# A change to a kernel

A Trainium2 kernel in raw Bass. Each change is traced through the code before it is run; then its result is given, and at the end why.

## The inputs

From the reference program:

~~~python
kernel_name = 'mk_cond_seq_d4_seqx_r4_7ec04a'
~~~

The reference program's inputs, by name, type and shape:

~~~text
x: float32 [4, 512, 256]
condB_gatescore: float32 [4]
itok_B_0_15: int32 [4]
itok_B_0_7: int32 [4]
itok_B_34_63: int32 [4]
fside_Bx16xSxS_0: float32 [4, 16, 512, 512]
mask_Bx1xSxS_bk0: bool [4, 1, 512, 512]
L0_cond_Wq: float32 [256, 256]
L0_cond_bq: float32 [256]
L0_cond_Wk: float32 [256, 256]
L0_cond_bk: float32 [256]
L0_cond_Wv: float32 [256, 256]
L0_cond_bv: float32 [256]
L0_cond_Wo: float32 [256, 256]
L0_cond_bo: float32 [256]
L0_cond_W1: float32 [256, 1024]
L0_cond_b1: float32 [1024]
L0_cond_W2: float32 [1024, 256]
L0_cond_b2: float32 [256]
L0_cond_gamma1: float32 [256]
L0_cond_beta1: float32 [256]
L0_cond_gamma2: float32 [256]
L0_cond_beta2: float32 [256]
L1_cond_down_W: float32 [64, 256]
L1_cond_down_b: float32 [64]
L1_cond_up_W: float32 [256, 64]
L1_cond_up_b: float32 [256]
L1_cond_expert_W: float32 [16, 64, 64]
L1_cond_expert_b: float32 [16, 64]
L1_cond_domain_emb: float32 [16, 64]
L1_cond_ln_gamma: float32 [256]
L1_cond_ln_beta: float32 [256]
L2_cond_Wi: float32 [8, 256, 1024]
L2_cond_bi: float32 [8, 1024]
L2_cond_Wo: float32 [8, 1024, 256]
L2_cond_bo: float32 [8, 256]
L2_cond_gamma: float32 [8, 256]
L2_cond_beta: float32 [8, 256]
L3_cond_W_ada: float32 [256, 512]
L3_cond_b_ada: float32 [512]
L3_cond_Wq: float32 [256, 256]
L3_cond_bq: float32 [256]
L3_cond_Wk: float32 [256, 256]
L3_cond_bk: float32 [256]
L3_cond_Wv: float32 [256, 256]
L3_cond_bv: float32 [256]
L3_cond_Wo: float32 [256, 256]
L3_cond_bo: float32 [256]
L3_cond_W1: float32 [256, 1024]
L3_cond_b1: float32 [1024]
L3_cond_W2: float32 [1024, 256]
L3_cond_b2: float32 [256]
L3_cond_g2: float32 [256]
L3_cond_beta2: float32 [256]
~~~

## The kernel

This version passes the check below. Parts that the changes do not touch are left out, as marked.

~~~python
from contextlib import ExitStack
import concourse.bass as bass
from concourse import mybir
P = 128
B, S, D, F = 4, 512, 256, 1024
H, DH = 16, 16
NT = S // P
ND = D // P
NF = F // P
A = 64
E16, E8 = 16, 8
GH = 4
HH = H // 2
UNITS = H * NT
QUADS = UNITS // GH
BATCH = 4 * GH
BATCHES = UNITS // BATCH
PT_RING = 8
ROW_RING = 32
BIAS_RING = 6
# ... lines 21 to 35 left out
PI_LIMIT = 3.1415925
ROUND = 12582912.0
RSQRT_MAGIC = 1597463007.0
# ... lines 39 to 44 stand in the diff
BIAS_AT = 3
VEC_LAG = 3
SUM_AT = 17
# ... lines 48 to 52 left out
SLOTS = 4
RSQRT_STEPS = 4 + 3 * 3
def at(tick, engine, step, *args):
    EVENTS.append((tick, engine, step, args))
# ... lines 57 to 89 left out
def plan_ffn(t, s, f):
    for j, (dt, da) in enumerate(zip((0, 0, 1, 3, 4, 5, 7, 8), (1, 1, 1, 5, 5, 5, 8, 8))):
        at(t + dt, "pe", "hidden", s, f, j)
        at(t + da, "a", "gelu", s, f, j)
    for i in range(NT):
# ... lines 95 to 100 stand in the diff
        at(t + i + 1, "v", "residual", s, l, i)
def qkv0(t, s):
    plan_turn(t, s, 0)
# ... lines 104 to 125 left out
def block3(t, s):
# ... lines 127 to 129 left out
def norm(k):
    return lambda t, s: plan_norm(t, s, k)
STACKS_AT = [(-6, 5)] + [(-28, 4)] * 2 + [(-7, 4)] + [(-28, 4)] * 3 + [(-7, 4)]
BESIDE = [
    [(0, norm(0), 1), (6, qkv0, 1), (24, norm(0), 2)],
    [(11, qkv0, 2), (12, norm(1), 0), (23, block0, 0), (48, norm(3), 0), (55, block2, 0), (72, norm(4), 0)],
    [(21, block0, 1), (15, norm(1), 1), (22, norm(5), 0), (46, qkv3, 0), (47, norm(3), 1), (58, block2, 1),
     (54, norm(0), 3), (76, norm(4), 1)],
    [(15, qkv0, 3), (19, norm(1), 2), (27, block0, 2), (28, norm(5), 1), (52, norm(3), 2)],
    [(11, qkv3, 1), (12, norm(6), 0), (23, block2, 2), (40, block3, 0), (41, norm(4), 2), (48, norm(5), 2)],
# ... lines 140 to 148 stand in the diff
plan_norm(-20, 0, 0)
at(-14, "v", "setup_scale")
qkv0(-14, 0)
# ... lines 152 to 155 left out
at(22, "v", "setup_weights")
for _a, _stages in enumerate(BESIDE):
    if _a:
# ... lines 159 to 170 stand in the diff
            at(last_tick("pe", "hidden", s0, f0) + 1, "sp", "w1", s, f)
            at(last_tick("pe", "ff_out", s0, f0) + 1, "sp", "w2", s, f)
        else:
            at(0, "sp", "w1", s, f)
            at(0, "sp", "w2", s, f)
    at(1, "sp", "expert", 0)
    at(24, "sp", "rows", 0)
    at(25, "sp", "bias_first")
    for s in range(1, B):
        at(last_tick("a", "expert", s - 1) + 1, "sp", "expert", s)
# ... lines 181 to 184 left out
def dense_steps(engine):
    steps = {}
    for t, e, step, args in EVENTS:
        if e == engine:
            steps.setdefault(t, []).append((step, args))
    return steps
def order(engine, step, key):
    found = sorted(((t, n, key(args)) for n, (t, e, st, args) in enumerate(EVENTS) if e == engine and st == step),
                   key=lambda x: x[:2])
    out = {}
    for _, _, k in found:
# ... lines 196 to 212 stand in the diff
        kind = "v" if e[0] == "v" else e
        cost = {"v": V_LOAD, "a": A_LOAD}.get(kind, {}).get(step, 0)
        load[kind, t] = load.get((kind, t), 0) + cost
    sides, v, a = [], 0.0, 0.0
    for U in range(ALL_UNITS):
        t = U + VEC_LAG
        n = 4 if ATTENTIONS[min(t, ALL_UNITS - 1) // UNITS][1] else (min(t, ALL_UNITS - 1) // (2 * GH) % NT + 1)
        biased = ATTENTIONS[min(t, ALL_UNITS - 1) // UNITS][1]
        v = 0.75 * v + (8 if biased else 1 + 1.4 * n) + sum(load.get(("v", t + d), 0) for d in (-1, 0)) / 2
# ... lines 222 to 236 left out
def build(nc, T, out):
    with ExitStack() as ctx:
# ... lines 239 to 242 left out
        ident = sb("ident", [P, P])
# ... lines 244 to 252 left out
        b2 = [sb(f"b2_{l}", [P, D]) for l in range(2)]
        b1 = [sb(f"b1_{l}", [P, NF]) for l in range(3)]
        norm_w = [sb(f"norm_w{l}", [P, 4]) for l in range(3)]
        w1 = sb("w1", [P, ND, F])
# ... lines 257 to 268 left out
        xy = [sb(f"xy{i}", [P, NT, D]) for i in range(B)]
        x1 = sb("x1", [P, NT, D])
        h = sb("h", [P, NT, D])
        hT = sb("hT", [P, ND, S])
# ... lines 273 to 276 left out
        gT = sb("gT", [P, NF, S])
        bias = sb("bias", [P, BIAS_RING, 2, S])
# ... lines 279 to 285 left out
        spread = sb("spread", [P, 2 * P])
        ctxn = sb("ctxn", [P, ND, S])
        parts = [gT[:, 0:6, :].rearrange("p n t -> p (n t)").bitcast(BF16)[:, 3 * S * i:3 * S * (i + 1)]
                 .rearrange("p (n t) -> p n t", t=S) for i in range(4)]
        rest = [gT[:, 6 + i, :] for i in range(2)]
        aT = gT[0:A, 0, :]
        eT = sb("eT", [A + 1, S])
        stats = sb("stats", [P, NT, 6])
# ... lines 294 to 308 left out
        bank = [ctx.enter_context(nc.psum_tensor(f"bank{i}", [P, S], F32)) for i in range(8)]
        score_bank, turn_bank, ctx_bank, dense_bank = bank[0:2], bank[2:4], bank[4], bank[5:8]
# ... lines 311 to 318 left out
        x_in = [sem(f"x_in{s}") for s in range(B)]
# ... lines 320 to 323 left out
        w1_in = sem("w1_in")
# ... lines 325 to 327 left out
        tok = [sem(f"tok{k}") for k in range(6)]
        t_psum = sem("t_psum")
        hT_a = sem("hT_a")
        hT_v = sem("hT_v")
# ... lines 332 to 350 left out
        ctx_norm = sem("ctx_norm")
        wo_psum = sem("wo_psum")
        wo_done = sem("wo_done")
        f1_psum = sem("f1_psum")
        g_done = sem("g_done")
        f2_psum = sem("f2_psum")
        ff_done = sem("ff_done")
        res_pool = sem("res_pool")
# ... lines 359 to 363 left out
        stored = sem("stored")
        ctx.enter_context(nc.allow_non_contiguous_dma(reason="vectors of a few hundred elements, features on the partitions"))
        block = ctx.enter_context(nc.Block())
        def unit(U):
# ... lines 368 to 386 stand in the diff
            _, _, _, t, _, _, hd, _ = unit(UNITS * a + n % (UNITS // 2) * 2)
            src = T["fside_Bx16xSxS_0"][ATTENTIONS[a][0], hd:hd + 3:2, t * P:(t + 1) * P, :]
            eng.dma_start(bias[:, n % BIAS_RING, :, :], src.rearrange("h p k -> p h k")).then_inc(bias_in[n % BIAS_RING], 16)
        def stack(eng, s, l, c):
            a, hs = ATT[s, l], slice(c * HH, (c + 1) * HH)
            eng.wait_ge(parts_out[2 * c], 16 * PARTS_Q * (a + 1))
            eng.wait_ge(parts_out[2 * c + 1], 16 * PARTS_K * (a + 1))
            if a:
                eng.wait_ge(s_psum, UNITS * (a - 1) + UNITS // 2 * (c + 1))
            for r, k, q0, k0 in STACK:
                rows = slice(r * DH, (r + k) * DH)
                eng.dma_start(qs[rows, hs, :],
                              q_dram[hs, q0:q0 + k].rearrange("h p d t -> (p d) h t")).then_inc(stack_in[c], 16)
                eng.dma_start(ks[rows, hs, :],
                              k_dram[hs, k0:k0 + k].rearrange("h p d t -> (p d) h t")).then_inc(stack_in[c], 16)
        @block.sync
        def _(sp):
            sp.dma_start(xy[0][:], T["x"][0].rearrange("(t p) d -> p t d", p=P)).then_inc(x_in[0], 16)
            sp.dma_start(norm_w[0][:, 0:2], T["L0_cond_gamma1"].rearrange("(c p) -> p c", p=P)).then_inc(load_a, 16)
            sp.dma_start(norm_w[0][:, 2:4], T["L0_cond_beta1"].rearrange("(c p) -> p c", p=P)).then_inc(load_a, 16)
# ... lines 407 to 413 left out
            sp.dma_start(idx[:, 0:B], T["itok_B_0_15"].unsqueeze(0)).then_inc(load_a, 16)
            sp.dma_start(idx[:, B:2 * B], T["itok_B_0_7"].unsqueeze(0)).then_inc(load_a, 16)
            for s in range(1, B):
                sp.dma_start(xy[s][:], T["x"][s].rearrange("(t p) d -> p t d", p=P)).then_inc(x_in[s], 16)
# ... lines 418 to 422 left out
            def load_w1(s, f):
                n = FFN[s, f]
                if n:
                    sp.wait_ge(f1_psum, NF * n)
                sp.dma_start(w1[:], ffn_source(s, f, 1).rearrange("(c p) n -> p c n", p=P)).then_inc(w1_in, 16)
# ... lines 428 to 432 left out
            def parts_to_dram(s, l, i):
                a, c, is_k = ATT[s, l], i // 2, i % 2
                hs = slice(c * HH, (c + 1) * HH)
                if a:
                    sp.wait_ge(stack_in[c], 96 * a)
                sp.wait_ge(lo_done, 4 * a + i + 1)
                dram, n = (k_dram, PARTS_K) if is_k else (q_dram, PARTS_Q)
# ... lines 440 to 445 stand in the diff
                    load_bias(sp, n)
            def expert(s):
# ... lines 448 to 453 left out
            def rows(s):
                if s:
                    sp.wait_ge(hT_a, TURN[s - 1, 4] + 1)
                    sp.wait_ge(hT_v, TURN[s - 1, 4] + 1)
                else:
                    sp.wait_ge(ada_out, 16)
                e8 = sp.value_load(idx[0:1, B + s:B + s + 1], min_val=0, max_val=E8 - 1)
                sp.dma_start(b1[1][:], T["L2_cond_bi"][bass.ds(e8, 1)].rearrange("a (j p) -> p (a j)", p=P)).then_inc(rows_in, 16)
                for j, name in enumerate(["L2_cond_bo", "L2_cond_gamma", "L2_cond_beta"]):
                    sp.dma_start(l2row[:, j, :], T[name][bass.ds(e8, 1)].rearrange("a d -> (a d)").partition_broadcast(P)).then_inc(rows_in, 16)
# ... lines 464 to 470 stand in the diff
                if 0 <= V < ALL_UNITS and V % 2 == 1 and V // UNITS in BIASED and bias_pair(V) + BIAS_RING < BIAS_PAIRS:
                    sp.wait_ge(pt_psum, V + 1)
# ... lines 473 to 478 stand in the diff
            def const(ins):
                n_const[0] += 1
                ins.then_inc(consts, 1)
                pool.wait_ge(consts, n_const[0])
            const(pool.memset(ident[:], 0.0))
            const(pool.affine_select(out=ident[:], in_=ident[:], compare_op=ALU.not_equal, fill=1.0, base=0,
# ... lines 485 to 528 left out
            pool.tensor_scalar(wq[1][:], wq[1][:], 0.25, None, ALU.mult).then_inc(setup_p, 1)
            pool.wait_ge(setup_p, 2)
            pool.tensor_scalar(bqk[1][:, 0:4:2], bqk[1][:, 0:4:2], 0.25, None, ALU.mult).then_inc(setup_p, 1)
# ... lines 532 to 535 left out
            def res(ins):
                pooled[0] += 1
                ins.then_inc(res_pool, 1)
            def res_landed():
                pool.wait_ge(res_pool, pooled[0])
            def res_l0(s):
                pool.wait_ge(tok[1], NT * NTH[s, 1] + NT)
# ... lines 543 to 547 left out
                res_landed()
            def res_l2(s):
                pool.wait_ge(rows_in, 16 * ROW_LOADS * (s + 1))
                pool.wait_ge(t_psum, TURN[s, 3] + 1)
                for t in range(NT):
                    res(pool.tensor_tensor(xy[s][:, t, :], xy[s][:, t, :], l2row[:, 0, :], ALU.add))
                res_landed()
            def res_l3(s):
                pool.wait_ge(tok[5], NT * NTH[s, 5] + NT)
# ... lines 557 to 562 stand in the diff
            def mask_term(m):
                pool.wait_ge(mask_in[m % 2], 16 * (m // 2 + 1))
                for keys in (slice(0, PIECE), slice(PIECE, S)):
                    pool.tensor_scalar(negmask[:, m % NT, keys], maskraw[:, m % 2, keys], NEG, None, ALU.mult).then_inc(mask_neg, 1)
                pool.wait_ge(mask_neg, 2 * (m + 1))
                if m + 2 < NT * B:
                    mask_load(m + 2)
            def mask_pair(n, t):
                pool.wait_ge(bias_in[n % BIAS_RING], 16 * (n // BIAS_RING + 1))
                for i in range(PIECES):
                    keys = slice(i % 2 * PIECE, (i % 2 + 1) * PIECE)
                    b_n = bias[:, n % BIAS_RING, i // 2, keys]
                    pool.tensor_tensor(b_n, b_n, negmask[:, t, keys], ALU.add).then_inc(masked, 1)
# ... lines 576 to 582 stand in the diff
                    _, _, c, t, e, j, _, _ = unit(V)
                    if c == 0 and e == 0 and j == 0:
                        mask_term(NT * ATTENTIONS[V // UNITS][0] + t)
                    mask_pair(bias_pair(V), t)
                for step, args in steps.get(U, []):
                    do[step](*args)
        @block.scalar
        def _(act):
# ... lines 591 to 601 left out
            def copy(U):
                a, l, c, t, e, j, hd, n = unit(U)
                act.wait_ge(pt_psum, U + 1)
                if U >= PT_RING:
                    act.wait_ge(ctx_psum, (U - PT_RING) // GH + 1)
                act.activation(pT[:, U % PT_RING, 0:n // P, :],
                               turn_bank[U % 2][:, 0:n].rearrange("p (k q) -> p k q", q=P),
                               ACT.Identity).then_inc(pt_a, 1)
            def spread_copy(p):
                act.wait_ge(spread_psum, p + 1)
                if p:
                    act.wait_ge(ctx_norm, p)
                act.activation(spread[:], ctx_bank[:, 2 * P:4 * P], ACT.Identity).then_inc(spread_done, 1)
            def feature_half(s, k):
                act.wait_ge(t_psum, TURN[s, k] + 1)
                w = {0: 0, 1: 1, 5: 2}.get(k)
                if w is None:
                    act.activation(hT[:, 0, :], dense_bank[0][:], ACT.Identity).then_inc(hT_a, 1)
# ... lines 620 to 625 stand in the diff
                if a:
                    act.wait_ge(parts_out[i], 16 * (PARTS_K if i % 2 else PARTS_Q) * a)
                act.activation(parts[i][:, 0, :], dense_bank[QK_BANK[i]][:], ACT.Identity,
                               bias=bqk[l][:, i:i + 1]).then_inc(hi_done, 1)
            def mid(s, l, i):
                act.wait_ge(rest_done, 4 * ATT[s, l] + i + 1)
                act.activation(parts[i][:, 1, :], rest[i % 2], ACT.Identity).then_inc(mid_done, 1)
            def gelu(s, f, j):
                n = FFN[s, f]
                if j == 0:
                    for i in range(4):
                        act.wait_ge(parts_out[i], 16 * (PARTS_K if i % 2 else PARTS_Q) * QKV_BEFORE[s, f])
                if f == 1 and j == 0:
                    act.wait_ge(rows_in, 16 * ROW_LOADS * (s + 1))
# ... lines 640 to 645 stand in the diff
            def expert(s):
                act.wait_ge(ad_psum, 5 * ADAPT[s] + 3)
                act.wait_ge(ad_wt, 2 * ADAPT[s] + 2)
                act.activation(eT[0:A, :], dense_bank[1][0:A, :], ACT.Identity, bias=exp_b[:, 2:3]).then_inc(ad_act, 1)
            def store(s):
                act.wait_ge(ff_done, 2 * FFN[s, 2] + 2)
                act.dma_start(out[s].rearrange("(t p) d -> p t d", p=P), xy[s][:]).then_inc(stored, 16)
            def setup_sin():
                act.wait_ge(setup_v, SETUP_ANGLES)
                act.activation(sin_t[:, 14:16, :], sin_t[:, 12:14, :], ACT.Sin).then_inc(setup_a, 1)
# ... lines 656 to 662 stand in the diff
            for U in range(FIRST, max(LAST + 1, ALL_UNITS + NORM_AT)):
                V = U - ACT_LAG
                if 0 <= V < ALL_UNITS and ON_ACT[V]:
# ... lines 666 to 670 left out
                    spread_copy(V // BATCH)
                if U == 16:
                    act.wait_ge(load_b, 16 * LOADS_B)
# ... lines 674 to 680 stand in the diff
            def step(ins):
                n_setup[0] += 1
                ins.then_inc(setup_v, 1)
# ... lines 684 to 720 left out
            def setup_weights():
# ... lines 722 to 725 left out
                step(v.tensor_copy(down_t[:], dense_bank[1][:, 0:ND * A].rearrange("p (c a) -> p c a", a=A)))
                step(v.tensor_copy(up_t[0:A, :], dense_bank[2][0:A, 0:D]))
                assert n_setup[0] == SETUP_V
            def state(s, k):
                return x1 if k == 1 else xy[s]
            def stats_of(s, k, i):
                if k == 0:
                    v.wait_ge(x_in[s], 16)
                for t in (2 * i, 2 * i + 1):
# ... lines 735 to 748 stand in the diff
                elif i == 2:
                    ins = v.tensor_scalar(bits.bitcast(I32), var.bitcast(I32), 1, None, ALU.logical_shift_right)
                elif i == 3:
                    ins = v.tensor_scalar(guess.bitcast(I32), bits.bitcast(I32), -1.0, RSQRT_MAGIC, ALU.mult, ALU.add)
                elif i % 3 == 1:
                    ins = v.tensor_tensor(sq, guess, guess, ALU.mult)
                elif i % 3 == 2:
                    ins = v.scalar_tensor_tensor(out=bits, in0=sq, scalar=-0.5, in1=var, op0=ALU.mult, op1=ALU.mult)
                else:
                    ins = v.scalar_tensor_tensor(out=guess, in0=bits, scalar=1.5, in1=guess, op0=ALU.add, op1=ALU.mult)
                if i:
                    count[0] += 1
                ins.then_inc(vec, 1)
                chain[0] = count[0]
# ... lines 763 to 765 left out
            def apply(s, k, i):
                v.wait_ge(vec, chain[0])
                if k in (0, 1, 6):
                    for t in (2 * i, 2 * i + 1):
                        v.tensor_scalar(h[:, t, :], state(s, k)[:, t, :], mv[:, t, 0:1], rstd[:, t:t + 1],
                                        ALU.subtract, ALU.mult).then_inc(tok[min(k, 5)], 1)
                else:
# ... lines 773 to 775 left out
                    for t in (2 * i, 2 * i + 1):
                        count[0] += 1
                        v.scalar_tensor_tensor(out=y[:, t, :], in0=y[:, t, :], scalar=mv[:, t, 0:1], in1=norm_rows(k)[0],
                                               op0=ALU.subtract, op1=ALU.mult).then_inc(vec, 1)
            def apply_late(s, k, i):
                y = xy[s]
                v.wait_ge(vec, count[0])
                for t in (2 * i, 2 * i + 1):
                    ins = v.scalar_tensor_tensor(out=y[:, t, :], in0=y[:, t, :], scalar=rstd[:, t:t + 1],
# ... lines 785 to 788 left out
                    else:
                        ins.then_inc(tok[3 if k == 3 else 4], 1)
                if k == 4:
                    v.wait_ge(vec, count[0])
            def feature_half(s, k):
                v.wait_ge(t_psum, TURN[s, k] + 1)
                w = {0: 0, 1: 1, 5: 2}.get(k)
                if w is None:
                    v.tensor_copy(hT[:, 1, :], dense_bank[1][:]).then_inc(hT_v, 1)
# ... lines 798 to 803 stand in the diff
                                       in1=parts[i][:, 0, :], op0=ALU.add, op1=ALU.subtract).then_inc(rest_done, 1)
            def lo(s, l, i):
                v.wait_ge(mid_done, 4 * ATT[s, l] + i + 1)
                v.tensor_tensor(parts[i][:, 2, :], rest[i % 2], parts[i][:, 1, :],
                                ALU.subtract).then_inc(lo_done, 1)
            def values_out(s, l, i):
                a = ATT[s, l]
# ... lines 811 to 813 left out
                for t in (2 * i, 2 * i + 1):
                    v.tensor_tensor(va[a % 2][:, t, :, 0:3:2, :],
                                    dense_bank[V_BANK[i]][:, (t % 2) * D:(t % 2 + 1) * D].rearrange("p (h e d) -> p h e d", e=2, d=DH),
                                    bv[l][:].rearrange("p (h e d) -> p h e d", e=2, d=DH), ALU.add).then_inc(v_done, 1)
            def pairs(psum):
                return psum[:].rearrange("p (t d) -> p t d", d=D)
            def residual(s, l, i):
                v.wait_ge(wo_psum, 2 * ATT[s, l] + i + 1)
                tt = slice(2 * i, 2 * i + 2)
                dst = xy[s] if l else x1
                link(v.tensor_tensor(dst[:, tt, :], pairs(dense_bank[i]), xy[s][:, tt, :], ALU.add))
                v.tensor_tensor(dst[:, tt, :], dst[:, tt, :], bo[l][:].unsqueeze(1).broadcast_to([P, 2, D]),
                                ALU.add).then_inc(wo_done, 1)
# ... lines 827 to 834 stand in the diff
                v.tensor_tensor(dst[:, tt, :], psum, dst[:, tt, :], ALU.add).then_inc(ff_done, 1)
                v.wait_ge(ff_done, 2 * n + i + 1)
                if f == 0:
                    for t in (2 * i, 2 * i + 1):
                        v.scalar_tensor_tensor(out=xy[s][:, t, :], in0=x1[:, t, :], scalar=gate[:, s:s + 1],
                                               in1=xy[s][:, t, :], op0=ALU.mult, op1=ALU.add).then_inc(tok[2], 1)
                        v.wait_ge(tok[2], NT * NTH[s, 2] + t + 1)
            def expert(s):
                v.wait_ge(ad_psum, 5 * ADAPT[s] + 1)
                v.tensor_copy(exp_wt[:], dense_bank[2][0:A, 0:A]).then_inc(ad_wt, 1)
                v.wait_ge(expert_in, 16 * EXPERT_LOADS * (s + 1))
                v.tensor_tensor(exp_b[:, 2:3], exp_b[:, 0:1], exp_b[:, 1:2], ALU.add).then_inc(ad_wt, 1)
            def up_add(s, i):
                v.wait_ge(ad_psum, 5 * ADAPT[s] + 4 + i)
                tt = slice(2 * i, 2 * i + 2)
                v.tensor_tensor(xy[s][:, tt, :], pairs(dense_bank[UP_BANK[i]]), xy[s][:, tt, :], ALU.add).then_inc(up_done, 1)
                v.wait_ge(up_done, 2 * ADAPT[s] + i + 1)
            def maxima(U):
# ... lines 853 to 857 left out
                else:
# ... lines 859 to 861 left out
                    v.tensor_tensor_reduce(out=prob_of(U), in0=score_bank[U % 2][:], in1=prob_of(U), scale=-1.0,
                                           scalar=3e38, op0=ALU.add, op1=ALU.min, accum_out=m).then_inc(max_done, 1)
            def copy(U):
                a, l, c, t, e, j, hd, n = unit(U)
                v.wait_ge(pt_psum, U + 1)
                if U >= PT_RING:
                    v.wait_ge(ctx_psum, (U - PT_RING) // GH + 1)
                v.tensor_copy(pT[:, U % PT_RING, 0:n // P, :],
                              turn_bank[U % 2][:, 0:n].rearrange("p (k q) -> p k q", q=P)).then_inc(pt_v, 1)
            def invert(p):
                u = BATCH * p % ROW_RING
                v.wait_ge(p_done, BATCH * (p + 1))
                link(v.reciprocal(rinv[:].rearrange("p (t j e) -> p t e j", e=2, j=GH),
                                  rsum[:, u:u + BATCH].rearrange("p (t e j) -> p t e j", e=2, j=GH)))
# ... lines 876 to 879 left out
            def normalize(p):
                a, b = divmod(p, BATCHES)
                c, t = b // 2, b % 2 * 2
# ... lines 883 to 891 stand in the diff
            small = [dense_steps(f"v{i}") for i in range(SLOTS)]
            def slot(i, U):
                for name, args in small[i].get(U, []):
                    do[name](*args)
            for U in range(FIRST, max(LAST + 1, ALL_UNITS + NORM_AT + 1)):
                slot(0, U)
# ... lines 898 to 916 left out
        def _(pe):
            def dense_banks_free(upto):
                if upto["qkv"]:
                    pe.wait_ge(v_done, 4 * upto["qkv"])
                    pe.wait_ge(rest_done, 4 * upto["qkv"])
                if upto["ffn"]:
                    pe.wait_ge(ff_done, 2 * upto["ffn"])
                if upto["out"]:
                    pe.wait_ge(wo_done, 2 * upto["out"])
                if upto["up"]:
                    pe.wait_ge(up_done, 2 * upto["up"])
                if upto["turn"]:
                    pe.wait_ge(hT_a, upto["turn"])
                    pe.wait_ge(hT_v, upto["turn"])
            issued = {"up": 0, "qkv": 0, "ffn": 0, "out": 0, "turn": 0}
            def turn_tokens(s, k):
                dense_banks_free(issued)
                src = h if k in (0, 1, 5) else xy[s]
                for t in range(NT):
                    pe.wait_ge(tok[k], NT * NTH[s, k] + t + 1)
                    for c in range(ND):
# ... lines 938 to 943 stand in the diff
            def qk(s, l, i):
                if i == 0:
                    hT_ready(s, 0 if l == 0 else 4)
# ... lines 947 to 951 left out
                if i == 2:
                    pe.wait_ge(v_done, 4 * ATT[s, l] + 2)
                if i == 3:
                    pe.wait_ge(rest_done, 4 * ATT[s, l] + 1)
                w, c0 = (wk[l] if i % 2 else wq[l]), (i // 2) * P
                for c in range(ND):
                    mm = pe.matmul(dense_bank[QK_BANK[i]][:], w[:, c, c0:c0 + P], hT[:, c, :], start=c == 0, stop=c == ND - 1)
                mm.then_inc(qk_psum, 1)
                if i == 3:
                    issued["qkv"] += 1
            def v_rows(s, l, i):
                if i:
                    pe.wait_ge(rest_done, 4 * ATT[s, l] + 2)
                for t in (2 * i, 2 * i + 1):
                    for c in range(ND):
                        mm = pe.matmul(dense_bank[V_BANK[i]][:, (t % 2) * D:(t % 2 + 1) * D], hT[:, c, t * P:(t + 1) * P],
# ... lines 968 to 974 stand in the diff
                    for c in range(ND):
# ... lines 976 to 982 stand in the diff
                if j == 0:
                    hT_ready(s, (1, 3, 5)[f])
                    pe.wait_ge(w1_in, 16 * (n + 1))
                if j >= 3:
                    pe.wait_ge(g_done, NF * n + j - 2)
                for c in range(ND):
                    mm = pe.matmul(dense_bank[FF_BANK[j]][:], w1[:, c, j * P:(j + 1) * P], hT[:, c, :],
                                   start=c == 0, stop=c == ND - 1)
                mm.then_inc(f1_psum, 1)
            def ff_out(s, f, t):
# ... lines 993 to 1006 stand in the diff
                pe.wait_ge(ff_done, 2 * FFN[s, 0] + 2)
                pe.transpose(dense_bank[2][0:A, 0:A], exp_w[:], ident[0:A, 0:A]).then_inc(ad_psum, 1)
            def down(s):
# ... lines 1010 to 1012 left out
                for c in range(ND):
                    mm = pe.matmul(dense_bank[0][0:A, :], down_t[:, c, :], hT[:, c, :], start=c == 0, stop=c == ND - 1)
                mm.then_inc(ad_psum, 1)
            def expert(s):
                pe.wait_ge(ad_act, 2 * ADAPT[s] + 1)
                pe.wait_ge(ad_wt, 2 * ADAPT[s] + 1)
                pe.matmul(dense_bank[1][0:A, :], exp_wt[:], aT, start=True, stop=True).then_inc(ad_psum, 1)
            def up(s):
                pe.wait_ge(ad_act, 2 * ADAPT[s] + 2)
                for t in range(NT):
                    mm = pe.matmul(dense_bank[UP_BANK[t // 2]][:, (t % 2) * D:(t % 2 + 1) * D], eT[:, t * P:(t + 1) * P],
                                   up_t[:], start=True, stop=True)
                    if t % 2:
                        mm.then_inc(ad_psum, 1)
                issued["up"] += 1
            def setup():
# ... lines 1029 to 1031 left out
                for c in range(ND):
                    mm = pe.matmul(dense_bank[0][0:B, :], sin_t[:, 22 + c, :], w_ada[:, c, :], start=c == 0, stop=c == ND - 1)
                mm.then_inc(setup_t, 1)
                for c in range(ND):
                    mm = pe.transpose(dense_bank[1][:, c * A:(c + 1) * A], down_raw[:, c * P:(c + 1) * P], ident[0:A, 0:A])
                mm.then_inc(setup_t, 1)
                for c in range(ND):
                    mm = pe.transpose(dense_bank[2][0:A, c * P:(c + 1) * P], up_raw[:, c, :], ident[:])
# ... lines 1040 to 1046 stand in the diff
                mm = pe.matmul(score_bank[U % 2][:, 0:n], qs[:, hd, t * P:(t + 1) * P], ks[:, hd, 0:n],
                               start=True, stop=l == 1)
                if l == 0:
                    mm = pe.matmul(score_bank[U % 2][:, n - P:n], identb[:], causal[:], start=False, stop=True)
                mm.then_inc(s_psum, 1)
# ... lines 1052 to 1055 left out
            def turn(U):
# ... lines 1057 to 1060 left out
                for k in range(n // P):
                    mm = pe.transpose(turn_bank[U % 2][:, k * P:(k + 1) * P], prob_of(U)[:, k * P:(k + 1) * P], ident[:])
                mm.then_inc(pt_psum, 1)
            def values(w):
                a, l, c, t, e, _, _, n = unit(GH * w)
                copied(GH * (w + 1))
                if w % QUADS == 0:
# ... lines 1068 to 1077 stand in the diff
            def spread_sums(p):
                pe.wait_ge(inv_done, p + 1)
                if p:
                    pe.wait_ge(spread_done, p)
                for w in range(2):
# ... lines 1083 to 1089 stand in the diff
                if U == 0:
                    pe.wait_ge(consts, CONSTS)
                if 0 <= U < ALL_UNITS:
                    scores(U)
                V = U - TURN_LAG
                if 0 <= V < ALL_UNITS:
                    turn(V)
                V = U - VALUES_AT
                if 0 <= V < ALL_UNITS and V % GH == 0:
# ... lines 1099 to 1104 left out
QK_BANK = (2, 0, 1, 2)
V_BANK = (1, 0)
FF_BANK = (2, 0, 1, 2, 0, 1, 2, 0)
FF_OUT_BANK = (1, 2)
UP_BANK = (2, 0)
# ... lines 1110 to 1124 left out
def kernel(**inputs):
# ... lines 1126 to 1131 left out
    half = D // 2
    step = np.float32(-math.log(10000.0) / (half - 1))
# ... lines 1134 to 1140 left out
~~~

## The check

Each version is built for the chip and then run in the instruction-level simulator with its race detector on. The run must end, and the outputs must be finite and agree with the reference within bounds. A version can fail by a data race, a semaphore race, a deadlock, NaN or inf, wrong values, a read of memory that it has not written, or a refusal by the build. The simulator fills memory that was never written with NaN and refuses most reads of bytes that still belong to an earlier tile.

## Change 1, to the kernel above

~~~diff
--- before.py
+++ after.py
@@ -39,6 +39,9 @@
 ATTENTIONS = [(0, 0), (1, 0), (2, 0), (0, 1), (3, 0), (1, 1), (2, 1), (3, 1)]
 ATT = {sl: a for a, sl in enumerate(ATTENTIONS)}
 ALL_UNITS = UNITS * len(ATTENTIONS)
+LAST_ATT = len(ATTENTIONS) - 1
+LAST_SEQ = ATTENTIONS[LAST_ATT][0]
+HALF = S // 2
 BIASED = {a: n for n, a in enumerate(a for a, (_, l) in enumerate(ATTENTIONS) if l == 1)}
 TURN_LAG = 2
 ACT_LAG = 3
@@ -95,6 +98,25 @@
         at(t + 9 + i, "pe", "ff_out", s, f, i)
     at(t + 11, "v", "ff_add", s, f, 0)
     at(t + 13, "v", "ff_add", s, f, 1)
+def plan_half(t, s, i):
+    at(t, "pe", "project", s, 1, i)
+    at(t + 1, "v", "residual", s, 1, i)
+    at(t + 2, "v", "stats", s, 6, i)
+    for r in range(RSQRT_STEPS):
+        at(t + 3 + r // SLOTS, f"v{r % SLOTS}", "rsqrt", s, 6, r, i)
+    at(t + 6, "v", "apply", s, 6, i)
+    at(t + 7, "p", "res_l3_half", s, i)
+    at(t + 7, "pe", "turn_half", s, i)
+    at(t + 8, "v", "feature_cols", s, i)
+    at(t + 8, "a", "feature_cols", s, i)
+    t += 10
+    for j, (dt, da) in enumerate(zip((0, 0, 1, 3, 4, 5, 7, 8), (1, 1, 1, 5, 5, 5, 8, 8))):
+        at(t + dt, "pe", "hidden_cols", s, i, j)
+        at(t + da, "a", "gelu_cols", s, i, j)
+    for x in range(2):
+        at(t + 9 + x, "pe", "ff_out", s, 2, 2 * i + x)
+    at(t + 11, "v", "ff_add", s, 2, i)
+    at(t + 12, "sp", "store_half", s, i)
 def plan_out(t, s, l):
     for i in range(2):
         at(t + i, "pe", "project", s, l, i)
@@ -140,9 +162,8 @@
     [(11, qkv3, 2), (12, norm(1), 3), (23, block0, 3), (48, norm(3), 3)],
     [(11, block2, 3), (12, norm(6), 1), (28, block3, 1), (29, norm(4), 3), (36, norm(5), 3), (45, qkv3, 3)],
     [(9, norm(6), 2), (15, block3, 2)],
-    [(9, norm(6), 3), (15, block3, 3)],
 ]
-OUTPUT_AT = [None, 8, 8, 12, 8, 8, 8, 8, 8]
+OUTPUT_AT = [None, 8, 8, 12, 8, 8, 8, 8]
 for _a, (_s, _l) in enumerate(ATTENTIONS):
     for _c, _t in enumerate(STACKS_AT[_a]):
         at(UNITS * _a + _t, "a" if _a + _c == 0 else "sp", "stack", _s, _l, _c)
@@ -159,12 +180,16 @@
         plan_out(UNITS * _a + OUTPUT_AT[_a], *ATTENTIONS[_a - 1])
     for _t, _plan, _s in _stages:
         _plan(UNITS * _a + _t, _s)
+HALF_AT = [40, 72]
+for _i, _t in enumerate(HALF_AT):
+    plan_half(UNITS * LAST_ATT + _t, LAST_SEQ, _i)
 def last_tick(engine, step, *args):
     return max(t for t, e, st, a in EVENTS if e == engine and st == step and a[:len(args)] == args)
 def first_tick(engine, step, *args):
     return min(t for t, e, st, a in EVENTS if e == engine and st == step and a[:len(args)] == args)
 def plan_loads():
-    ffns = sorted((first_tick("pe", "hidden", s, f), s, f) for s in range(B) for f in range(3))
+    ffns = sorted((first_tick("pe", "hidden_cols" if (s, f) == (LAST_SEQ, 2) else "hidden", *((s,) if (s, f) == (LAST_SEQ, 2) else (s, f))), s, f)
+                  for s in range(B) for f in range(3))
     for n, (_, s, f) in enumerate(ffns):
         if n:
             _, s0, f0 = ffns[n - 1]
@@ -196,17 +221,21 @@
         out.setdefault(k, len(out))
     return out
 TURN = order("pe", "turn_tokens", lambda a: a)
+TURN[LAST_SEQ, 5] = len(TURN)
 NTH = {(s, k): sum(1 for x in TURN if x[1] == k and TURN[x] < n) for (s, k), n in TURN.items()}
+NTH[LAST_SEQ, 5] = sum(1 for x in TURN if x[1] == 5) - 1
 FFN = order("pe", "hidden", lambda a: a[:2])
+FFN[LAST_SEQ, 2] = len(FFN)
 QKV = order("pe", "qk", lambda a: a[:2])
 OUTP = order("pe", "project", lambda a: a[:2])
 QKV_BEFORE = {sf: sum(1 for t, e, st, a in EVENTS if e == "pe" and st == "qk" and a[2] == 0 and t < t0)
               for t0, sf in sorted((t, a[:2]) for t, e, st, a in EVENTS if e == "pe" and st == "hidden" and a[2] == 0)}
+QKV_BEFORE[LAST_SEQ, 2] = len(ATTENTIONS)
 ADAPT = order("pe", "down", lambda a: a[0])
 assert QKV == ATT and OUTP == ATT and all(ADAPT[s] == s for s in range(B))
-V_LOAD = {"stats": 8, "rsqrt": 2, "apply": 9, "apply_late": 9, "feature_half": 7, "rest": 8, "lo": 8, "v": 8, "residual": 14,
+V_LOAD = {"stats": 8, "rsqrt": 2, "apply": 9, "apply_late": 9, "feature_half": 7, "feature_cols": 4, "rest": 8, "lo": 8, "v": 8, "residual": 14,
           "ff_add": 12, "expert": 3, "up_add": 7}
-A_LOAD = {"feature_half": 7, "hi": 7, "mid": 7, "gelu": 10, "down": 20, "expert": 6}
+A_LOAD = {"feature_half": 7, "feature_cols": 4, "hi": 7, "mid": 7, "gelu": 10, "gelu_cols": 8, "down": 20, "expert": 6}
 def copy_sides():
     load = {}
     for t, e, step, _ in EVENTS:
@@ -368,19 +397,23 @@
             a, u = divmod(U, UNITS)
             l = ATTENTIONS[a][1]
             c, t, e, j = u // (2 * NT * GH), u // (2 * GH) % NT, u // GH % 2, u % GH
+            if a == LAST_ATT:
+                t, c = u // (4 * GH), u // (2 * GH) % 2
             return a, l, c, t, e, j, HH * c + 2 * j + e, (t + 1) * P if l == 0 else S
         def bias_pair(U):
             return (BIASED[U // UNITS] * UNITS + U % UNITS) // 2
         def prob_of(U):
             _, l, _, _, _, _, _, n = unit(U)
             return prob[:, U % 3, 0:n] if l == 0 else bias[:, bias_pair(U) % BIAS_RING, U % 2, :]
-        def res_count(s, layer):
+        def res_count(s, layer, i_half=1):
             name, n = {0: ("res_l0", 2), 2: ("res_l2", 1), 3: ("res_l3", 1)}[layer]
             total = 0
             for _, _, step, args in sorted((t, i, st, a) for i, (t, e, st, a) in enumerate(EVENTS)
                                            if e == "p" and st.startswith("res")):
-                total += NT * (2 if step == "res_l0" else 1)
+                total += {"res_l0": 2 * NT, "res_l3_half": NT // 2}.get(step, NT)
                 if step == name and args[0] == s:
+                    return total
+                if step == "res_l3_half" and (s, layer) == (LAST_SEQ, 3) and args[1] == i_half:
                     return total
         def load_bias(eng, n):
             a = [x for x in BIASED if BIASED[x] == n // (UNITS // 2)][0]
@@ -440,6 +473,10 @@
                 for j in range(n):
                     sp.dma_start(dram[hs, j].rearrange("h d t -> h (d t)"),
                                  parts[i][:, j % 3, :]).then_inc(parts_out[i], 16)
+            def store_half(s, i):
+                sp.wait_ge(ff_done, 2 * FFN[s, 2] + i + 1)
+                tt = slice(2 * i, 2 * i + 2)
+                sp.dma_start(out[s].rearrange("(t p) d -> p t d", p=P)[:, tt, :], xy[s][:, tt, :]).then_inc(stored, 16)
             def bias_first():
                 sp.wait_ge(setup_v, SETUP_V)
                 for n in range(BIAS_RING):
@@ -464,7 +501,7 @@
                 sp.dma_start(ada[:], ada_dram[s].partition_broadcast(P)).then_inc(rows_in, 16)
             steps = dense_steps("sp")
             do = {"parts": parts_to_dram, "stack": lambda s, l, c: stack(sp, s, l, c), "w1": load_w1, "w2": load_w2,
-                  "expert": expert, "rows": rows, "bias_first": bias_first}
+                  "expert": expert, "rows": rows, "store_half": store_half, "bias_first": bias_first}
             sp.wait_ge(load_a, 16 * LOADS_A)
             for U in range(FIRST, LAST + 1):
                 V = U - BIAS_AT
@@ -473,6 +510,7 @@
                     load_bias(sp, bias_pair(V) + BIAS_RING)
                 for step, args in steps.get(U, []):
                     do[step](*args)
+            sp.wait_ge(stored, 16 * (B + 1))
         @block.gpsimd
         def _(pool):
             n_const = [0]
@@ -557,6 +595,11 @@
                 for t in range(NT):
                     res(pool.tensor_tensor(xy[s][:, t, :], xy[s][:, t, :], b2[1][:], ALU.add))
                 res_landed()
+            def res_l3_half(s, i):
+                pool.wait_ge(tok[5], NT * NTH[s, 5] + 2 * (i + 1))
+                for t in (2 * i, 2 * i + 1):
+                    res(pool.tensor_tensor(xy[s][:, t, :], xy[s][:, t, :], b2[1][:], ALU.add))
+                res_landed()
             def mask_load(m):
                 pool.dma_start(maskraw[:, m % 2, :],
                                T["mask_Bx1xSxS_bk0"][m // NT, 0, m % NT * P:(m % NT + 1) * P, :]).then_inc(mask_in[m % 2], 16)
@@ -576,7 +619,7 @@
                 pool.wait_ge(masked, PIECES * (n + 1))
             for m in range(2):
                 mask_load(m)
-            steps, do = dense_steps("p"), {"res_l0": res_l0, "res_l2": res_l2, "res_l3": res_l3}
+            steps, do = dense_steps("p"), {"res_l0": res_l0, "res_l2": res_l2, "res_l3": res_l3, "res_l3_half": res_l3_half}
             for U in range(FIRST, LAST + 1):
                 V = U + MASK_AHEAD
                 if 0 <= V < ALL_UNITS and V // UNITS in BIASED and V % 2 == 0:
@@ -620,6 +663,11 @@
                 else:
                     act.activation(hT[:, 0, :], dense_bank[0][:], ACT.Identity, scale=norm_w[w][:, 0:1],
                                    bias=norm_w[w][:, 2:3]).then_inc(hT_a, 1)
+            def feature_cols(s, i):
+                cols = slice(HALF * i, HALF * (i + 1))
+                act.wait_ge(t_psum, TURN[s, 5] + 1 + i)
+                act.activation(hT[:, 0, cols], dense_bank[0][:, cols], ACT.Identity, scale=norm_w[2][:, 0:1],
+                               bias=norm_w[2][:, 2:3]).then_inc(hT_a, 1)
             def hi(s, l, i):
                 a = ATT[s, l]
                 act.wait_ge(qk_psum, 4 * a + i + 1)
@@ -640,6 +688,11 @@
                 act.wait_ge(f1_psum, NF * n + j + 1)
                 act.activation(gT[:, j, :], dense_bank[FF_BANK[j]][:], ACT.Gelu_apprx_sigmoid if f == 2 else ACT.Gelu,
                                bias=b1[f][:, j:j + 1]).then_inc(g_done, 1)
+            def gelu_cols(s, i, j):
+                n, cols = FFN[s, 2], slice(HALF * i, HALF * (i + 1))
+                act.wait_ge(f1_psum, NF * (n + i) + j + 1)
+                act.activation(gT[:, j, cols], dense_bank[FF_BANK[j]][:, cols], ACT.Gelu_apprx_sigmoid,
+                               bias=b1[2][:, j:j + 1]).then_inc(g_done, 1)
             def down(s):
                 act.wait_ge(ad_psum, 5 * ADAPT[s] + 2)
                 act.activation(aT, dense_bank[0][0:A, :], ACT.Gelu, bias=down_b[:]).then_inc(ad_act, 1)
@@ -656,7 +709,7 @@
                 act.wait_ge(setup_a, 1)
                 act.activation(sin_t[:, 16:18, :], sin_t[:, 14:16, :], ACT.Exp, scale=-1.0).then_inc(setup_a, 1)
             steps = dense_steps("a")
-            do = {"feature_half": feature_half, "stack": lambda s, l, c: stack(act, s, l, c), "hi": hi, "mid": mid, "gelu": gelu, "down": down, "expert": expert,
+            do = {"feature_half": feature_half, "feature_cols": feature_cols, "gelu_cols": gelu_cols, "stack": lambda s, l, c: stack(act, s, l, c), "hi": hi, "mid": mid, "gelu": gelu, "down": down, "expert": expert,
                   "store": store, "setup_sin": setup_sin}
             act.wait_ge(load_a, 16 * LOADS_A)
             act.wait_ge(setup_v, SETUP_SCALE)
@@ -674,7 +727,6 @@
                     act.wait_ge(setup_p, 3)
                 for step, args in steps.get(U, []):
                     do[step](*args)
-            act.wait_ge(stored, 16 * B)
         @block.vector
         def _(v):
             n_setup = [0]
@@ -735,14 +787,15 @@
                     count[0] += 1
                     v.bn_stats(stats[:, t, :], state(s, k)[:, t, :]).then_inc(vec, 1)
             chain = [0]
-            def rsqrt(s, k, i):
+            def rsqrt(s, k, i, half=None):
                 var, bits, guess, sq = nwt[:, 0, :], nwt[:, 1, :], rstd[:], nwt[:, 2, :]
                 v.wait_ge(vec, chain[0] if i else count[0])
                 if i == 0:
-                    for t in range(NT):
+                    tiles = range(NT) if half is None else range(2 * half, 2 * half + 2)
+                    for t in tiles:
                         count[0] += 1
                         ins = v.bn_aggr(mv[:, t, :], stats[:, t, :])
-                        if t < NT - 1:
+                        if t < tiles[-1]:
                             ins.then_inc(vec, 1)
                 elif i == 1:
                     ins = v.tensor_scalar(var, mv[:, :, 1], 1e-12 if k == 4 else 1e-5, None, ALU.add)
@@ -798,6 +851,11 @@
                 else:
                     v.tensor_scalar(hT[:, 1, :], dense_bank[1][:], norm_w[w][:, 1:2], norm_w[w][:, 3:4],
                                     ALU.mult, ALU.add).then_inc(hT_v, 1)
+            def feature_cols(s, i):
+                cols = slice(HALF * i, HALF * (i + 1))
+                v.wait_ge(t_psum, TURN[s, 5] + 1 + i)
+                v.tensor_scalar(hT[:, 1, cols], dense_bank[1][:, cols], norm_w[2][:, 1:2], norm_w[2][:, 3:4],
+                                ALU.mult, ALU.add).then_inc(hT_v, 1)
             def rest_of(s, l, i):
                 v.wait_ge(hi_done, 4 * ATT[s, l] + i + 1)
                 v.scalar_tensor_tensor(out=rest[i % 2], in0=dense_bank[QK_BANK[i]][:], scalar=bqk[l][:, i:i + 1],
@@ -827,8 +885,8 @@
                 v.wait_ge(wo_done, 2 * ATT[s, l] + i + 1)
             def ff_add(s, f, i):
                 n, tt = FFN[s, f], slice(2 * i, 2 * i + 2)
-                if i == 0:
-                    v.wait_ge(res_pool, res_count(s, (0, 2, 3)[f]))
+                if i == 0 or (s, f) == (LAST_SEQ, 2):
+                    v.wait_ge(res_pool, res_count(s, (0, 2, 3)[f], i))
                 v.wait_ge(f2_psum, 2 * n + i + 1)
                 psum = pairs(dense_bank[FF_OUT_BANK[i]])
                 dst = xy[s] if f else x1
@@ -883,9 +941,13 @@
                 if b == 0 and a:
                     v.wait_ge(wo_psum, 2 * a)
                 v.wait_ge(spread_done, p + 1)
-                v.tensor_tensor(ctxn[:, c, t * P:(t + 2) * P], ctx_bank[:, 0:2 * P], spread[:], ALU.mult).then_inc(ctx_norm, 1)
+                if a == LAST_ATT:
+                    v.tensor_tensor(ctxn[:, :, b * P:(b + 1) * P], ctx_bank[:, 0:2 * P].rearrange("p (c q) -> p c q", q=P),
+                                    spread[:].rearrange("p (c q) -> p c q", q=P), ALU.mult).then_inc(ctx_norm, 1)
+                else:
+                    v.tensor_tensor(ctxn[:, c, t * P:(t + 2) * P], ctx_bank[:, 0:2 * P], spread[:], ALU.mult).then_inc(ctx_norm, 1)
             steps = dense_steps("v")
-            do = {"stats": stats_of, "rsqrt": rsqrt, "apply": apply, "apply_late": apply_late,
+            do = {"stats": stats_of, "feature_cols": feature_cols, "rsqrt": rsqrt, "apply": apply, "apply_late": apply_late,
                   "feature_half": feature_half, "rest": rest_of, "lo": lo, "v": values_out, "residual": residual,
                   "ff_add": ff_add, "expert": expert, "up_add": up_add, "setup_angles": setup_angles, "setup_scale": setup_scale,
                   "setup_silu": setup_silu, "setup_weights": setup_weights}
@@ -938,6 +1000,27 @@
                         mm = pe.transpose(dense_bank[c][:, t * P:(t + 1) * P], src[:, t, c * P:(c + 1) * P], ident[:])
                 mm.then_inc(t_psum, 1)
                 issued["turn"] += 1
+            def turn_half(s, i):
+                dense_banks_free(issued)
+                pe.wait_ge(ff_done, 2 * FFN[s, 2] + i)
+                for t in (2 * i, 2 * i + 1):
+                    pe.wait_ge(tok[5], NT * NTH[s, 5] + t + 1)
+                    for c in range(ND):
+                        mm = pe.transpose(dense_bank[c][:, t * P:(t + 1) * P], h[:, t, c * P:(c + 1) * P], ident[:])
+                mm.then_inc(t_psum, 1)
+                issued["turn"] += 1
+            def hidden_cols(s, i, j):
+                n, cols = FFN[s, 2], slice(HALF * i, HALF * (i + 1))
+                if j == 0:
+                    pe.wait_ge(hT_a, TURN[s, 5] + 1 + i)
+                    pe.wait_ge(hT_v, TURN[s, 5] + 1 + i)
+                    pe.wait_ge(w1_in, 16 * (n + 1))
+                if j >= 3:
+                    pe.wait_ge(g_done, NF * (n + i) + j - 2)
+                for c in range(ND):
+                    mm = pe.matmul(dense_bank[FF_BANK[j]][:, cols], w1[:, c, j * P:(j + 1) * P], hT[:, c, cols],
+                                   start=c == 0, stop=c == ND - 1)
+                mm.then_inc(f1_psum, 1)
             def hT_ready(s, k):
                 pe.wait_ge(hT_a, TURN[s, k] + 1)
                 pe.wait_ge(hT_v, TURN[s, k] + 1)
@@ -968,7 +1051,11 @@
                                        wv[l][:, c, :], start=c == 0, stop=c == ND - 1)
                 mm.then_inc(v_psum, 1)
             def project(s, l, i):
-                if i == 0:
+                if ATT[s, l] == LAST_ATT:
+                    dense_banks_free(issued)
+                    pe.wait_ge(ff_done, 2 * FFN[s, 2] + i)
+                    pe.wait_ge(ctx_norm, BATCHES * LAST_ATT + 2 * (i + 1))
+                elif i == 0:
                     dense_banks_free(issued)
                     pe.wait_ge(ctx_norm, BATCHES * (ATT[s, l] + 1))
                 for t in (2 * i, 2 * i + 1):
@@ -976,7 +1063,7 @@
                         mm = pe.matmul(dense_bank[i][:, (t % 2) * D:(t % 2 + 1) * D], ctxn[:, c, t * P:(t + 1) * P],
                                        wo[l][:, c, :], start=c == 0, stop=c == ND - 1)
                 mm.then_inc(wo_psum, 1)
-                if i == 1:
+                if i == 1 and ATT[s, l] != LAST_ATT:
                     issued["out"] += 1
             def hidden(s, f, j):
                 n = FFN[s, f]
@@ -993,14 +1080,15 @@
                 n = FFN[s, f]
                 if t == 0:
                     pe.wait_ge(w2_in, 16 * (n + 1))
+                done = NF * (n + 1) if (s, f) == (LAST_SEQ, 2) and t == 2 else NF * n
                 for j in range(NF):
-                    if t == 0 and j in (0, 6, 7):
-                        pe.wait_ge(g_done, NF * n + max(6, j + 1))
+                    if (t == 0 or done > NF * n) and j in (0, 6, 7):
+                        pe.wait_ge(g_done, done + max(6, j + 1))
                     mm = pe.matmul(dense_bank[FF_OUT_BANK[t // 2]][:, (t % 2) * D:(t % 2 + 1) * D],
                                    gT[:, j, t * P:(t + 1) * P], w2[:, j, :], start=j == 0, stop=j == NF - 1)
                 if t % 2:
                     mm.then_inc(f2_psum, 1)
-                if t == NT - 1:
+                if t == NT - 1 and (s, f) != (LAST_SEQ, 2):
                     issued["ffn"] += 1
             def turn_expert(s):
                 pe.wait_ge(expert_in, 16 * EXPERT_LOADS * (s + 1))
@@ -1040,7 +1128,7 @@
                 mm.then_inc(setup_t, 1)
             def scores(U):
                 a, l, c, t, e, j, hd, n = unit(U)
-                if U % (UNITS // 2) == 0:
+                if a == LAST_ATT and U % UNITS in (0, 2 * GH) or a != LAST_ATT and U % (UNITS // 2) == 0:
                     pe.wait_ge(stack_in[hd // HH], 96 * (a + 1))
                 if U >= 2:
                     pe.wait_ge(p_done if unit(U - 2)[1] == 0 else max_done, U - 1)
@@ -1068,10 +1156,11 @@
                     pe.wait_ge(v_done, 4 * (a + 1))
                 if GH * w % BATCH == 0 and w:
                     pe.wait_ge(ctx_norm, GH * w // BATCH)
+                slot = c if a == LAST_ATT else t % 2
                 for k in range(n // P):
                     for j in range(GH):
                         v_h = va[a % 2][:, k, GH * c + j, :, :].rearrange("p x d -> p (x d)")[:, e * DH:e * DH + 32]
-                        mm = pe.matmul(ctx_bank[32 * j:32 * (j + 1), t % 2 * P:(t % 2 + 1) * P], v_h,
+                        mm = pe.matmul(ctx_bank[32 * j:32 * (j + 1), slot * P:(slot + 1) * P], v_h,
                                        pT[:, (GH * w + j) % PT_RING, k, :],
                                        start=e == 0 and k == 0, stop=e == 1 and k == n // P - 1)
                 mm.then_inc(ctx_psum, 1)
@@ -1083,7 +1172,7 @@
                     mm = pe.transpose(ctx_bank[:, (2 + w) * P:(3 + w) * P], rwide[:, w, :], ident[:])
                 mm.then_inc(spread_psum, 1)
             steps = dense_steps("pe")
-            do = {"turn_tokens": turn_tokens, "qk": qk, "v": v_rows, "project": project, "hidden": hidden,
+            do = {"turn_tokens": turn_tokens, "turn_half": turn_half, "hidden_cols": hidden_cols, "qk": qk, "v": v_rows, "project": project, "hidden": hidden,
                   "ff_out": ff_out, "turn_expert": turn_expert, "down": down, "expert": expert, "up": up, "setup": setup}
             pe.wait_ge(consts, 2)
             for U in range(FIRST, max(LAST + 1, ALL_UNITS + NORM_AT + 1)):
~~~

### Trace

1. The hunks, in order.
- Constants: LAST_ATT = 7, LAST_SEQ = 3, HALF = 256.
- `plan_half`: new events per half i, covering project, residual, stats, rsqrt, apply, res_l3_half, turn_half, feature_cols, hidden_cols, gelu_cols, ff_out, ff_add and store_half.
- Tables: the ninth BESIDE row and OUTPUT_AT entry go; HALF_AT = [40, 72]; `plan_loads` keys the last FFN on hidden_cols.
- TURN, NTH, FFN and QKV_BEFORE gain entries for sequence 3; loads are re-weighted.
- `unit`: in attention 7, t = u//16 and c = u//8%2. `res_count` counts halves.
- SP: `store_half` and the final wait on `stored`; the ACT wait is removed.
- Pool: `res_l3_half`.
- ACT: `feature_cols` (hT, bank 0) and `gelu_cols` (gT, dense banks).
- Vector: half `rsqrt`, `feature_cols` (bank 1), `ff_add` wait, `normalize` layout of ctxn.
- PE: `turn_half`, `hidden_cols`, `project`, `ff_out` waits, `scores` stack wait, `values` slot.

2. Unit order. For attention 7, u=0..7 gives t=0, c=0; u=8..15 gives t=0, c=1; u=16 gives t=1; u=63 gives t=3, c=1, e=1, j=3. A batch of 16 is one query tile with both head halves. `bias_pair` units share c, t, e, and j steps 0,1 or 2,3, so heads hd and hd+2 still match `hd:hd + 3:2`. `mask_term` fires at u=0,16,32,48, four times. `values` uses `slot = c`, and `normalize` writes `ctxn[:, :, b * P:(b + 1) * P]` from columns (c q). That matches, and the [P,2,128] shapes agree.

3. Is stack 1 there for unit 8? `scores` waits at `U % UNITS in (0, 2 * GH)`; at 456, hd=8 selects stack_in[1] >= 768. SP issues that stack at tick 448+4=452, after a bias wait on pt_psum of at most 450, which PE meets at tick 451. The stack itself waits s_psum >= 448, already issued. No cycle.

4. Project and ctx_norm. Half 0 waits for 28+2=30 (batches 28, 29 = tiles 0, 1); half 1 for 32. Ticks 488 and 520 are each 8 after the batch ends at 480 and 512, the offset OUTPUT_AT gives elsewhere. The later normalize calls write columns 256.. while project 0 reads 0..255: disjoint. `pe.wait_ge(ff_done, 2 * FFN[s, 2] + i)` is 22, then 23, so half 1 starts its banks after half 0's ff_add.

5. Counts. NTH[3,5] = 4-1 = 3; tok[5] goes 12 to 14 to 16; `res_l3_half` waits 14 and 16, turn_half 13..16. TURN+1+i matches t_psum, hT_a and hT_v, one increment per half. f1_psum and g_done run 88..96 and 96..104, matching `NF * (n + i)`. res_pool gains 2 per half, as `NT // 2` says. stored: three full stores and two halves = 5×16 = 16*(B+1). All agree.

6. Does half `rsqrt` read unwritten mv? `mv[:, :, 1]` covers four tiles; tiles 2,3 hold values from earlier norms, finite. Half 1 recomputes rstd for all tiles and apply reads only its own two. `t < tiles[-1]` leaves the last bn_aggr to the common increment, so count rises by 2 and vec by 2. Closed.

7. hT, h, gT, w1. feature_cols waits t_psum, after earlier PE readers of hT in order. gelu_cols 1 writes gT columns 256..511, ff_out 0 and 1 read 0..255. The parts DMAs aliasing gT were waited by the (2,2) gelu on ACT, with QKV_BEFORE 8. w1 loads wait f1_psum 88. w2 is awaited at t=0 and held through t=3. Closed.

8. Dense banks, half 0. Project uses bank 0; residual reads it before tok[5], hence before turn_half writes banks 0 and 1. hidden_cols j=0 (bank 2) follows ff_done 22. j=1, 2 (banks 0, 1) follow hT_a and hT_v. j=3..7 wait g_done for gelu j-3, the same bank. ff_out t=0 writes FF_OUT_BANK[0] = bank 1; bank 1's last hidden tile is j=5, and `max(6, j + 1)` at j=0 gives 88+6, so gelu 5 is done. Ordered.

9. Dense banks, half 1. Project 1 uses bank 1 after ff_done 23. Turn and hidden are ordered as before. ff_out t=2 writes `dense_bank[FF_OUT_BANK[1]]` = bank 2, columns 0..255. What last used bank 2? FF_BANK = (2,0,1,2,0,1,2,0), so hidden j=6, read by `gelu_cols(3, 1, 6)` at columns 256..511. The wait at t=2, j=0 is `done + max(6, 1)` = 96+6 = 102: gelus 0..5 only. Gelu 6 makes 103, which PE awaits only at contraction step j=6 of the same t=2 group. Can another wait close it? hidden j=7 waits 96+5=101. The `w2_in` wait is for t==0 only, and ff_out calls no dense_banks_free. Nothing orders matmuls t=2, j=0..5 after gelu 6.

10. Was it ordered before? In a full FFN, t=0 and t=1 run first in bank 1 and t=0's j=7 wait reaches 8 gelus, so bank 2 was drained before t=2. The half form drops that lead-in; the constant 6 fits bank 1, not bank 2.

11. Do they meet? At ticks 530 and later the 512 attention units have ended. As gelu 5 completes, g_done 102 releases PE into bank 2, and ACT begins gelu 6, reading bank 2, next. Bytes differ (0..255 against 256..511), but the Trainium skill's PSUM page says an engine pair collides per bank × quadrant whether or not columns are disjoint, raising PSUM_COLLISION and wrong reads. All 128 partitions are used by both, so all quadrants match.

12. Remaining places. t=3 writes columns 256..511 after t=2's wait on 104, so it is clean. ff_add 1 reads bank 2 after f2_psum 24. store_half waits ff_done 23 and 24. No deadlock or shape fault found.

13. Ranking: the one fault found is an unordered PE write and ACT read of bank 2 in the second half, met on the normal schedule; all counts and layouts otherwise close. The forecast is a PSUM bank conflict, reported as a data race. The remaining doubt is whether disjoint columns of one bank are held against the kernel.

Verdict before the run: it fails with a data race (chance of passing: 14 in 100).

### Result

The version failed with a data race.

~~~text
PsumBankConflict: PSUM bank conflict (core 0): Activation READ(bank7) and the earlier PE WRITE(bank7) both use PSUM bank 7, partitions 0-31, and nothing orders them: the earlier instruction is PE instruction #5164 and engine Activation is only synchronized with PE instructions through #5156.
Prior Instruction I-16522 :  PE Matmult out=[dt.float32@bank7_set:[[512, 128], [1, 256]]] in=[dt.float32@w2_set+1280:[[2048, 128], [1, 256]], dt.float32@gT_set+2816:[[4096, 128], [1, 128]]] start_tensor_calc=False stop_tensor_calc=False tile_size=(128, 128) tile_position=(0, 0) 
Current Instruction I-4681 : ACT Activation wait:S[f1_psum]>=103 out=[dt.float32@gT_set+3328:[[4096, 128], [1, 256]]] in=[dt.float32@bank7_set+256:[[512, 128], [1, 256]], dt.float32@b1_2_set+6:[[8, 128], [1, 1]], 1, 0] func=ActivationFunctionType.Gelu_apprx_sigmoid  update:S[g_done]++1
~~~

## Trying a fix

Step 9 found it. Activation's read, waiting f1_psum>=103 at bank7+256, is gelu 6; PE #5164 at w2_set+1280 is the t=2, j=5 matmul. bank7 is dense_bank[2]. Bank 2 needs `max(7, j + 1)`, hence g_done 103, before its first matmul.

~~~diff
--- before.py
+++ after.py
@@ -1082,7 +1082,8 @@
                     pe.wait_ge(w2_in, 16 * (n + 1))
                 done = NF * (n + 1) if (s, f) == (LAST_SEQ, 2) and t == 2 else NF * n
+                drained = 7 if done > NF * n else 6
                 for j in range(NF):
                     if (t == 0 or done > NF * n) and j in (0, 6, 7):
-                        pe.wait_ge(g_done, done + max(6, j + 1))
+                        pe.wait_ge(g_done, done + max(drained, j + 1))
                     mm = pe.matmul(dense_bank[FF_OUT_BANK[t // 2]][:, (t % 2) * D:(t % 2 + 1) * D],
                                    gT[:, j, t * P:(t + 1) * P], w2[:, j, :], start=j == 0, stop=j == NF - 1)
~~~

With `drained` at 7, t=2 starts only after g_done 103, so gelu 6 has left bank 2; gelu 7 reads bank 0. No cycle arises, since hidden tiles 6 and 7 are issued before ff_out. Half 0 keeps 6, which fits bank 1. The waits at j=6 and j=7 stay 103 and 104. The remaining risk is a second fault hidden in the new tail, though its printed counts close. Chance of passing: 88 in 100.

The patched version passed the check.

The pass confirms that this wait was the fault the run reported; the patched version was not run on a chip. It is a cure: the last reader of bank 2 is now counted before PE writes there. It gives up the overlap of gelu 6 with the matmuls j = 0 to 5 of t = 2. The wait at j = 6 for t = 2 is now redundant, and half 0 keeps its old counts.

## Why change 1 failed

The deciding rule, in the message and on the Trainium skill's PSUM page, is bank × quadrant, even at disjoint columns. In the kernel before the change, t = 0 and t = 1 ran first in `dense_bank[1]`, and t = 0's j = 7 waited for all eight gelus before t = 2. By that page a chip would be harmed if the accesses overlap in time: an error and wrong reads (not run).

The trace in hindsight. The forecast was right. Step 9 decided it, and steps 10 and 11 hold as well.

One side remark is false. Step 4 says an offset of 8 is what "OUTPUT_AT gives elsewhere", but one entry of that list is 12; nothing rested on it.

The result settles step 13's doubt whether disjoint columns count: the checker objects although the columns differ. The patched version's pass also supports the ordering and counts closed in steps 2 to 8 and 12, as far as the simulator tests them.

To carry over. When a pass that fills accumulator banks is split in parts, recheck each wait constant against the bank the part now writes first: the write must be ordered after the last reader of that bank in the quadrants it writes, even if that reader reads other columns.
